# A change to a kernel

A Trainium2 kernel in raw Bass. Each change is traced through the code before it is run; then its result is given, and at the end why.

## The inputs

From the reference program:

~~~python
kernel_name = 'mk_recurrent_d1_jaxref_r4_699e76'
~~~

The reference program's inputs, by name, type and shape:

~~~text
L0_attn_x: float32 [4, 512, 512]
L0_attn_wq: float32 [2048, 512]
L0_attn_wk: float32 [512, 512]
L0_attn_wv: float32 [512, 512]
L0_attn_wo: float32 [512, 2048]
L0_ffn_gate_w: float32 [512, 1536]
L0_ffn_up_w: float32 [512, 1536]
L0_ffn_down_w: float32 [1536, 512]
L0_ffn_gate_scale: float32 [1536]
L0_ffn_up_scale: float32 [1536]
L0_ffn_down_scale: float32 [512]
~~~

## The kernel

This version passes the check below. Parts that the changes do not touch are left out, as marked.

~~~python
from contextlib import ExitStack
import concourse.bass as bass
from concourse import mybir
F32 = mybir.dt.float32
F32R = mybir.dt.float32r
I32 = mybir.dt.int32
ALU = mybir.AluOpType
ACT = mybir.ActivationFunctionType
P = 128
NB, S, D = 4, 512, 512
H, HKV, DH = 16, 4, 128
FF = 1536
EPS = 1e-5
KT = D // P
TT = S // P
MT = FF // P
NG = HKV
HG = H // HKV
PT = 2 + HG
ROT = DH // 2
BLOCKS = [(i, j) for i in range(TT) for j in range(i + 1)]
NBL = len(BLOCKS)
# ... lines 23 to 28 stand in the diff
F8_SCALE = 1.5 * 2.0**20
F8_FLOOR = 1.5 * 2.0**14
def attention_mlp_kernel(nc, x_nat, x_t, attn_w, out_w, mlp_w, scales, rope_tab, decay_tab, ident_in, out):
    ctx = ExitStack()
    with ctx:
        sem = lambda name: ctx.enter_context(nc.semaphore(name))
        def sb(name, shape, dt=F32, scope=ctx):
            return scope.enter_context(nc.sbuf_tensor(name, shape, dt))
        xn_dram = nc.dram_tensor("xn_split", (NB, P, 2, KT, S), F32, kind="Internal").ap()
        g_dram = nc.dram_tensor("mlp_gate", (KT, P, NB * S), F32, kind="Internal").ap()
# ... lines 39 to 61 stand in the diff
        mv = sb("mv", [P, TT, 2], scope=mlp)
        rs = sb("rs", [P, 6, TT], scope=mlp)
        rstd = sb("rstd", [P, NB, TT], scope=mlp)
        nmr = sb("nmr", [P, NB, TT], scope=mlp)
        mlp.close()
# ... lines 67 to 91 stand in the diff
                return xn0[:, part, k, :]
            return xn123[:, tb - 1, part, k, :]
        x_in = [sem("x_in0"), sem("x_in1")]; w_in = [sem("w_in0"), sem("w_in1")]; const_in = sem("const_in"); ident_sem = sem("ident_sem")
        stats_d = sem("stats_d"); var_d = sem("var_d"); pow_c = sem("pow_c"); pow_d = sem("pow_d"); newton = sem("newton")
        rstd_d = sem("rstd_d")
        normed = sem("normed"); ln_t = sem("ln_t"); ln_hi = sem("ln_hi"); ln_lo = sem("ln_lo")
        k_exp = sem("k_exp"); k_made = sem("k_made"); k_added = sem("k_added"); w_ready = sem("w_ready")
        gu_done = sem("gu_done"); silu_d = sem("silu_d"); f_d = sem("f_d"); f_hi = sem("f_hi"); f_lo = sem("f_lo")
        down_d = sem("down_d"); gate_d = sem("gate_d"); gate_out = [sem("gate_out0"), sem("gate_out1")]; xn_out = sem("xn_out")
        aw_in = sem("aw_in"); aw_hi = sem("aw_hi"); aw_lo = sem("aw_lo")
# ... lines 102 to 114 stand in the diff
                with eng.Fori(0, NB - 1) as b:
                    step(g * NB + b, g, b, b + 1, False, False, False)
                step(g * NB + (NB - 1), g, NB - 1, 0, True, False, False)
            g = NG - 1
            group_start(g)
            with eng.Fori(0, NB - 1) as b:
# ... lines 121 to 123 left out
        def _(sp):
            def load_x(tb):
                sp.dma_start(x_sb[:, tb % 2], x_nat[tb]).then_inc(x_in[tb % 2], 16)
            def load_w(m):
                if m >= 2:
                    sp.wait_ge(w_ready, m - 1)
                half = 3 * KT * P
                sp.dma_start(stage[:, (m % 2) * half:(m % 2 + 1) * half], mlp_w[m]).then_inc(w_in[m % 2], 16)
            def spill_xn(tb):
# ... lines 133 to 152 stand in the diff
            spill_xn(3)
            def load_aw(g):
                sp.dma_start(stage[:], attn_w[g]).then_inc(aw_in, 16)
            def store_gates(tb):
                for d in range(KT):
# ... lines 158 to 174 stand in the diff
                sp.wait_ge(ow_lo, g * HG + HG)
                sp.dma_start(stage[:], attn_w[g + 1]).then_inc(aw_in, 16)
            def step(n, g, b, b_next, edge, final, last):
                if not last:
                    sp.wait_ge(proj_d, n * PT + PT)
                    sp.dma_start(xn0[:].bitcast(F32), xn_dram[b_next]).then_inc(xn_in, 16)
                if edge:
                    sp.wait_ge(decayed, n * NBL + NBL)
                    sp.dma_start(decay[:], decay_tab[g + 1]).then_inc(decay_in, 16)
                    sp.wait_ge(aw_lo, g * PT + 2 * PT)
                    sp.dma_start(stage[:, 0:HG * D], out_w[g + 1]).then_inc(ow_in, 16)
                if final:
                    def load_fin(u):
                        sp.dma_start(fin_in[:, u % 2, 0, :], x_t[u, :, bass.ts(b, S)]).then_inc(fin_ld[u % 2], 16)
                        sp.dma_start(fin_in[:, u % 2, 1, :], g_dram[u, :, bass.ts(b, S)]).then_inc(fin_ld[u % 2], 16)
                    load_fin(0)
                    load_fin(1)
                    for u in range(KT):
                        sp.wait_ge(fin_d, b * KT + u + 1)
                        sp.dma_start(out[u, :, bass.ts(b, S)], fin[:, u % 2, :]).then_inc(stored[u % 2], 16)
                        if u + 2 < KT:
                            load_fin(u + 2)
            run_steps(sp, group_start, step)
            for parity in range(2):
                sp.wait_ge(stored[parity], 8 * KT * NB)
        @block.scalar
        def _(act):
# ... lines 202 to 216 stand in the diff
                    act.wait_ge(f_d, tb * MT + m - 1)
                act.activation(sg[:, m % 2, :], gu_ps[(2 * m) % 3][:], ACT.Silu,
# ... lines 219 to 236 stand in the diff
                norm(TT + m)
# ... lines 238 to 244 stand in the diff
            def ow_split_hi(g):
                act.wait_ge(ow_in, g * 16 + 16)
                for h in range(HG):
                    act.copy(ow[:, 0, h, :], stage[:, bass.ts(h, D)]).then_inc(ow_hi, 1)
            act.wait_ge(w_ready, MT)
            act.wait_ge(ln_t, NB * TT)
            for t in range(PT):
                aw_split_hi(0, t)
            with act.Fori(1, NB) as tb:
# ... lines 254 to 263 stand in the diff
                act.wait_ge(qk_sum, n * QK + r + 1)
# ... lines 265 to 271 stand in the diff
                    act.wait_ge(vt_d, n)
                act.copy(vt_sb[:], proj_ps[1][:]).then_inc(vt_copied, 1)
            def v_round(n):
                act.wait_ge(vt_d, n + 1)
# ... lines 276 to 289 stand in the diff
                    act.wait_ge(out_d, n * KT)
                act.copy(o_r[:, 0, :, bass.ts(i, P)],
                         o_ps[i % 2][:].rearrange("p (h c) -> p h c", h=HG)).then_inc(o_hi, 1)
            def score_round(n, t):
                act.wait_ge(decayed, n * NBL + t + 1)
                if t >= SRING:
                    act.wait_ge(pv_d, n * NBL + t - SRING + 1)
                elif t == 0:
# ... lines 298 to 319 stand in the diff
        def _(dve):
            def mean_var(tb):
                dve.wait_ge(x_in[tb % 2], 16 * (tb // 2 + 1))
                if tb >= 1:
                    dve.wait_ge(rstd_d, tb)
                for j in range(TT):
                    dve.bn_stats(stats[:, j, :], x_sb[:, tb % 2, j, :]).then_inc(stats_d, 1)
# ... lines 327 to 330 left out
                dve.tensor_scalar(rs[:, 0, :], mv[:, :, 1], EPS, None, ALU.add).then_inc(var_d, 1)
            def inv_std(tb):
                dve.wait_ge(pow_d, tb + 1)
                c = 9 * tb + 4
                dve.tensor_tensor(rs[:, 3, :], rs[:, 2, :], rs[:, 2, :], ALU.mult).then_inc(newton, 1)
                dve.wait_ge(newton, c + 1)
                dve.tensor_tensor(rs[:, 4, :], rs[:, 3, :], rs[:, 0, :], ALU.mult).then_inc(newton, 1)
                dve.wait_ge(newton, c + 2)
                dve.tensor_scalar(rs[:, 5, :], rs[:, 4, :], -0.5, 1.5, ALU.mult, ALU.add).then_inc(newton, 1)
                dve.wait_ge(newton, c + 3)
                dve.tensor_tensor(rstd[:, tb, :], rs[:, 5, :], rs[:, 2, :], ALU.mult).then_inc(newton, 1)
                dve.wait_ge(newton, c + 4)
                dve.tensor_tensor(rs[:, 3, :], mv[:, :, 0], rstd[:, tb, :], ALU.mult).then_inc(newton, 1)
                dve.wait_ge(newton, c + 5)
                dve.tensor_scalar(nmr[:, tb, :], rs[:, 3, :], -1.0, None, ALU.mult).then_inc(rstd_d, 1)
            def norm_lo(i):
                tb, j = divmod(i, TT)
                dve.wait_ge(ln_hi, i + 1)
# ... lines 349 to 371 stand in the diff
                dve.wait_ge(silu_d, tb * MT + m + 1)
                if m >= 2 or not (isinstance(tb, int) and tb == 0):
                    dve.wait_ge(f_lo, tb * MT + m - 1)
                dve.scalar_tensor_tensor(out=fz[:, m % 2, :], in0=gu_ps[(2 * m + 1) % 3][:],
# ... lines 376 to 400 stand in the diff
                dve.wait_ge(aw_hi, g * PT + t + 1)
                dve.tensor_tensor(aw[:, 1, t, :, :],
                                  stage[:, bass.ts(t, KT * P)].rearrange("p (k c) -> p k c", k=KT),
                                  aw[:, 0, t, :, :].bitcast(F32), ALU.subtract).then_inc(aw_lo, 1)
            def ow_split_lo(g):
                for h in range(HG):
                    dve.wait_ge(ow_hi, g * HG + h + 1)
                    dve.tensor_tensor(ow[:, 1, h, :], stage[:, bass.ts(h, D)],
                                      ow[:, 0, h, :].bitcast(F32), ALU.subtract).then_inc(ow_lo, 1)
            for t in range(PT):
                aw_split_lo(0, t)
            with dve.Fori(1, NB) as tb:
# ... lines 413 to 446 stand in the diff
                if t >= TRING:
                    dve.wait_ge(s_lo, n * NBL + t - TRING + 1)
                elif t == 0:
                    if_later(dve, n, lambda: dve.wait_ge(s_lo, n * NBL))
                dve.tensor_tensor(s_sb[:, t % TRING, :, :], sc_ps[t % TRING][:].rearrange("p (h c) -> p h c", h=HG),
                                  decay[:, i - j, :, :], ALU.mult).then_inc(decayed, 1)
            def o_rest(n, i):
                dve.wait_ge(o_hi, n * TT + i + 1)
                dve.tensor_tensor(o_r[:, 1, :, bass.ts(i, P)], o_ps[i % 2][:].rearrange("p (h c) -> p h c", h=HG),
# ... lines 456 to 462 stand in the diff
                dve.wait_ge(fin_ld[u % 2], b * 64 + (u // 2 + 1) * 32)
                dve.tensor_tensor(fin_in[:, u % 2, 1, :], acc[:, b, u, :], fin_in[:, u % 2, 1, :],
                                  ALU.mult).then_inc(fin_p, 1)
                dve.wait_ge(fin_p, b * KT + u + 1)
                if u >= 2:
                    dve.wait_ge(stored[u % 2], (b * (KT // 2) + u // 2) * 16)
                else:
                    if_later(dve, b, lambda: dve.wait_ge(stored[u % 2], b * (KT // 2) * 16))
# ... lines 471 to 481 stand in the diff
                if not last:
                    rotate(n + 1, 0)
                for i in range(TT):
# ... lines 485 to 499 stand in the diff
            run_steps(dve, lambda g: None, step)
        @block.gpsimd
        def _(pool):
            pool.memset(rs[:, 1, :], -0.5).then_inc(pow_c, 1)
            pool.wait_ge(pow_c, 1)
            def power(tb):
                pool.wait_ge(var_d, tb + 1)
                if tb >= 1:
                    pool.wait_ge(rstd_d, tb)
                pool.tensor_tensor(rs[:, 2, :], rs[:, 0, :], rs[:, 1, :], ALU.pow).then_inc(pow_d, 1)
            half = 3 * KT * P
# ... lines 511 to 520 stand in the diff
            power(1)
            w_add(1)
            for m in range(MT):
                if m + 2 < MT:
                    w_add(m + 2)
                if m % TT == 1 and m // TT + 2 < NB:
                    power(m // TT + 2)
                fuse_rest(0, m)
            with pool.Fori(1, NB) as tb:
# ... lines 530 to 562 stand in the diff
            def products(dst, pairs, start=True, stop=True):
                for x, (a, b) in enumerate(pairs):
                    last = pe.matmul(dst, a, b, start=start and x == 0, stop=stop and x == len(pairs) - 1)
# ... lines 566 to 575 stand in the diff
                first = isinstance(tb, int) and tb == 0
                if not first or q >= 3:
                    was = q - 3
                    pe.wait_ge(f_d if was % 2 else silu_d, tb * MT + was // 2 + 1)
                products(gu_ps[q % 3][:], [(gu_w[:, m, s, k, :], xn_tb(tb, part, k))
# ... lines 581 to 590 stand in the diff
            for i in range(TT):
                ln_transpose(i)
            pe.wait_ge(ln_lo, TT)
            for m in range(MT):
                pe.wait_ge(w_ready, m + 1)
# ... lines 596 to 612 stand in the diff
                if g_edge is not None:
# ... lines 614 to 628 stand in the diff
                    pe.wait_ge(v_lo, n)
                for j in range(TT):
                    last = pe.transpose(vt_ps[:, bass.ts(j, P)], vt_sb[:, bass.ts(j, P)], ident[:])
                last.then_inc(vt_d, 1)
            def projections(n, g_edge=None, skip_first=False):
                for tile in range(skip_first, PT):
                    project(n, tile, g_edge)
                    if tile == 3:
                        transpose_v(n)
            def scores(n, t):
                i, j = BLOCKS[t]
                if t >= TRING:
# ... lines 641 to 647 stand in the diff
                i, j = BLOCKS[t]
                if t == 0:
                    pe.wait_ge(v_lo, n + 1)
                if j == 0:
                    if i >= 2:
                        pe.wait_ge(o_lo, n * TT + i - 1)
                    elif i == 0:
                        if_later(pe, n, lambda: pe.wait_ge(o_lo, n * TT))
                pe.wait_ge(s_lo, n * NBL + t + 1)
# ... lines 657 to 671 stand in the diff
                        project(n + 1, 0, g_edge)
                    if t >= LAG:
                        times_v(n, t - LAG)
                if not last:
                    projections(n + 1, g_edge, skip_first=True)
# ... lines 677 to 687 stand in the diff
        wait()
def _constants():
    import numpy as np
    f = np.float32
    inv = f(1.0) / np.power(f(10000.0), np.arange(0, DH, 2, dtype=f) / f(DH)).astype(f)
    angle = (np.arange(S, dtype=f)[:, None] * inv[None, :]).astype(f).T.astype(np.float64)
    cos, sin = np.cos(angle), np.sin(angle)
    rope = np.stack([np.concatenate([cos, cos]), np.concatenate([-sin, sin])], axis=1).astype(f)
# ... lines 696 to 699 left out
    decay = table.reshape(NG, HG, P, TT, P).transpose(0, 2, 3, 1, 4).astype(f)
    return rope, np.ascontiguousarray(decay), np.eye(P, dtype=f)
def kernel(L0_attn_x, L0_attn_wq, L0_attn_wk, L0_attn_wv, L0_attn_wo, L0_ffn_gate_w, L0_ffn_up_w, L0_ffn_down_w,
# ... lines 703 to 708 left out
    x_nat = c(x.reshape(NB, TT, P, D).transpose(0, 2, 1, 3))
    x_t = c(x.reshape(NB * S, KT, P).transpose(1, 2, 0))
    wq = np.asarray(L0_attn_wq).reshape(NG, HG, DH, KT, P)
    wk = np.asarray(L0_attn_wk).reshape(NG, 1, DH, KT, P)
    wv = np.asarray(L0_attn_wv).reshape(NG, 1, DH, KT, P)
    attn_w = c(np.concatenate([wk, wv, wq], axis=1).transpose(0, 4, 1, 3, 2).reshape(NG, P, PT * KT * P))
    out_w = c(np.asarray(L0_attn_wo).reshape(D, NG, HG, P).transpose(1, 3, 2, 0).reshape(NG, P, HG * D))
# ... lines 716 to 720 left out
    rope, decay, ident = _constants()
    arrays = {"x_nat": x_nat, "x_t": x_t, "attn_w": attn_w, "out_w": out_w, "mlp_w": mlp_w, "scales": scales,
              "rope": rope, "decay": decay, "ident": ident}
    nc = bacc.Bacc("TRN2", target_bir_lowering=False, num_devices=1)
    args = [nc.dram_tensor(f"in_{k}", a.shape, F32, kind="ExternalInput").ap() for k, a in arrays.items()]
    out = nc.dram_tensor("out_t", (KT, P, NB * S), F32, kind="ExternalOutput").ap()
# ... lines 727 to 729 left out
    return got.reshape(D, NB, S).transpose(1, 2, 0)
~~~

## The check

Each version is built for the chip and then run in the instruction-level simulator with its race detector on. The run must end, and the outputs must be finite and agree with the reference within bounds. A version can fail by a data race, a semaphore race, a deadlock, NaN or inf, wrong values, a read of memory that it has not written, or a refusal by the build. The simulator fills memory that was never written with NaN and refuses most reads of bytes that still belong to an earlier tile.

## Change 1, to the kernel above

~~~diff
--- before.py
+++ after.py
@@ -23,6 +23,10 @@
 LAST = [max(t for t, (i, _) in enumerate(BLOCKS) if i == q) for q in range(TT)]
 LAG = 3
 SRING = 4
+HEAD = 3
+RRING = 3
+FLAG = 2
+FRING = FLAG + 1
 TRING = 3
 QK = 1 + HG
 EXP_MASK = 0x7F800000
@@ -39,23 +43,21 @@
         ident = sb("ident", [P, P])
         xn0 = sb("xn0", [P, 2, KT, S], F32R)
         stage = sb("stage", [P, PT * KT * P])
-        base = nc.sbuf_base
         early = ExitStack()
         x_sb = sb("x_sb", [P, 2, TT, D], scope=early)
-        xn_sb = sb("xn_sb", [P, 2, D], scope=early)
-        magic = sb("magic", [P, 3 * KT * P], scope=early)
-        nc_top_early = nc.sbuf_base
+        magic = sb("magic", [P, 2, 3 * KT * P], scope=early)
+        early_end = nc.sbuf_base
         early.close()
         aw = sb("aw", [P, 2, PT, KT, P], F32R)
-        pad = nc_top_early - nc.sbuf_base
-        if pad > 0:
-            sb("pad", [P, pad // 4])
+        rope = sb("rope", [P, 2, S])
+        assert nc.sbuf_base <= early_end
+        sb("rest_of_early", [P, max(early_end - nc.sbuf_base, 4) // 4])
         mlp = ExitStack()
         xn123 = sb("xn123", [P, NB - 1, 2, KT, S], F32R, scope=mlp)
         gu_w = sb("gu_w", [P, MT, 3, KT, P], F32R, scope=mlp)
         sg = sb("sg", [P, 2, S], scope=mlp)
         fz = sb("fz", [P, 2, S], scope=mlp)
-        fsplit = sb("fsplit", [P, 3, 2, S], F32R, scope=mlp)
+        fsplit = sb("fsplit", [P, FRING, 2, S], F32R, scope=mlp)
         gout = sb("gout", [P, 2, S], scope=mlp)
         scale_sb = sb("scale_sb", [P, 2 * MT + KT], scope=mlp)
         stats = sb("stats", [P, TT, 6], scope=mlp)
@@ -67,25 +69,24 @@
         q_r = sb("q_r", [P, 2, HG, S], F32R)
         k_r = sb("k_r", [P, 2, S], F32R)
         v_r = sb("v_r", [P, 2, TT, DH], F32R)
-        rot1 = sb("rot1", [P, 2, S])
-        rot2 = sb("rot2", [P, 2, S])
+        ow = sb("ow", [P, 2, HG, D], F32R)
+        s_sb = sb("s_sb", [P, TRING, HG, P])
         vt_sb = sb("vt_sb", [P, S])
-        rope = sb("rope", [P, 2, S])
-        ow = sb("ow", [P, 2, HG, D], F32R)
+        acc = sb("acc", [P, NB, KT, S])
         o_r = sb("o_r", [P, 2, HG, S], F32R)
-        s_sb = sb("s_sb", [P, TRING, HG, P])
         s_r = sb("s_r", [P, SRING, 2, HG, P], F32R)
         decay = sb("decay", [P, TT, HG, P])
-        acc = sb("acc", [P, NB, KT, S])
+        rot1 = sb("rot1", [P, RRING, S])
+        rot2 = sb("rot2", [P, RRING, S])
         fin_in = sb("fin_in", [P, 2, 2, S])
         fin = sb("fin", [P, 2, S])
         bank = [ctx.enter_context(nc.psum_tensor(f"bank{i}", [P, 512], F32)) for i in range(8)]
         down_ps = bank[0:4]
         gu_ps = bank[4:7]
-        ln_ps = bank[7]
         sc_ps = bank[0:3]
         o_ps = [bank[3], bank[6]]
-        proj_ps = bank[4:6]
+        proj_ps = [bank[4], bank[5], bank[0], bank[1], bank[2], bank[4]]
+        out_ps = [bank[5], bank[0], bank[4], bank[5]]
         vt_ps = bank[7]
         def xn_tb(tb, part, k):
             if isinstance(tb, int) and tb == 0:
@@ -102,13 +103,15 @@
         ow_in = sem("ow_in"); ow_hi = sem("ow_hi"); ow_lo = sem("ow_lo")
         rope_in = sem("rope_in"); decay_in = sem("decay_in"); xn_in = sem("xn_in")
         zeroed = sem("zeroed")
-        proj_d = sem("proj_d"); rot_d = sem("rot_d"); qk_sum = sem("qk_sum"); qk_hi = sem("qk_hi"); qk_lo = sem("qk_lo")
+        proj_d = sem("proj_d"); turned = sem("turned"); rot_d = sem("rot_d"); qk_sum = sem("qk_sum"); qk_hi = sem("qk_hi"); qk_lo = sem("qk_lo")
         vt_copied = sem("vt_copied"); vt_d = sem("vt_d"); v_hi = sem("v_hi"); v_lo = sem("v_lo")
         score_d = sem("score_d"); decayed = sem("decayed"); s_hi = sem("s_hi"); s_lo = sem("s_lo")
         pv_d = sem("pv_d"); o_hi = sem("o_hi"); o_lo = sem("o_lo")
         out_d = sem("out_d"); acc_d = sem("acc_d")
         fin_ld = [sem("fin_ld0"), sem("fin_ld1")]; fin_p = sem("fin_p"); fin_d = sem("fin_d"); stored = [sem("stored0"), sem("stored1")]
         block = ctx.enter_context(nc.Block())
+        def ln_ps(i):
+            return down_ps[i] if i < TT else bank[7]
         def run_steps(eng, group_start, step):
             with eng.Fori(0, NG - 1) as g:
                 group_start(g)
@@ -133,20 +136,24 @@
                 sp.wait_ge(ln_lo, TT * (tb + 1))
                 src = xn0[:] if tb == 0 else xn123[:, tb - 1]
                 sp.dma_start(xn_dram[tb], src.bitcast(F32)).then_inc(xn_out, 16)
+            for parity in range(2):
+                sp.sem_inc(gate_out[parity], 16)
             load_x(0)
             sp.dma_start(ident[:], ident_in).then_inc(ident_sem, 16)
             load_w(0)
             load_w(1)
             load_x(1)
             sp.dma_start(scale_sb[:], scales).then_inc(const_in, 16)
-            spill_xn(0)
-            sp.wait_ge(normed, TT)
+            sp.wait_ge(ln_t, TT)
             load_x(2)
             for m in range(2, MT):
                 load_w(m)
-                if m == 6:
-                    sp.wait_ge(normed, 2 * TT)
+                if m == 2:
+                    spill_xn(0)
+                if m == 5:
+                    sp.wait_ge(ln_t, 2 * TT)
                     load_x(3)
+                if m == 7:
                     spill_xn(1)
                 if m == 10:
                     spill_xn(2)
@@ -158,17 +165,19 @@
                     sp.wait_ge(gate_d, tb * KT + d + 1)
                     sp.dma_start(g_dram[d, :, bass.ts(tb, S)], gout[:, d % 2, :]).then_inc(gate_out[d % 2], 16)
             sp.wait_ge(w_ready, MT)
+            sp.wait_ge(ln_t, NB * TT)
             load_aw(0)
+            sp.dma_start(rope[:], rope_tab).then_inc(rope_in, 16)
             store_gates(0)
             with sp.Fori(1, NB) as tb:
                 store_gates(tb)
-            sp.dma_start(rope[:], rope_tab).then_inc(rope_in, 16)
+            sp.wait_ge(down_d, NB * MT)
             sp.dma_start(decay[:], decay_tab[0]).then_inc(decay_in, 16)
             sp.wait_ge(aw_lo, PT)
             sp.dma_start(stage[:, 0:HG * D], out_w[0]).then_inc(ow_in, 16)
             sp.wait_ge(xn_out, 16 * NB)
             for parity in range(2):
-                sp.wait_ge(gate_out[parity], 8 * KT * NB)
+                sp.wait_ge(gate_out[parity], 8 * KT * NB + 16)
             def group_start(g):
                 if isinstance(g, int) and g == NG - 1:
                     return
@@ -202,15 +211,13 @@
             def norm(i):
                 tb, j = divmod(i, TT)
                 act.wait_ge(rstd_d, tb + 1)
-                if i >= 2:
-                    act.wait_ge(ln_t, i - 1)
-                act.activation(xn_sb[:, i % 2, :], x_sb[:, tb % 2, j, :], ACT.Identity,
+                act.activation(x_sb[:, tb % 2, j, :], x_sb[:, tb % 2, j, :], ACT.Identity,
                                bias=nmr[:, tb, j:j + 1], scale=rstd[:, tb, j:j + 1]).then_inc(normed, 1)
             def norm_hi(i):
                 tb, j = divmod(i, TT)
                 act.wait_ge(ln_t, i + 1)
                 dst = xn0[:, 0, :, bass.ts(j, P)] if tb == 0 else xn123[:, tb - 1, 0, :, bass.ts(j, P)]
-                act.copy(dst, ln_ps[:].rearrange("p (k c) -> p k c", k=KT)).then_inc(ln_hi, 1)
+                act.copy(dst, ln_ps(i)[:].rearrange("p (k c) -> p k c", k=KT)).then_inc(ln_hi, 1)
             def silu_gate(tb, m):
                 act.wait_ge(gu_done, tb * (2 * MT) + 2 * m + 1)
                 if m >= 2 or not (isinstance(tb, int) and tb == 0):
@@ -219,18 +226,18 @@
                                scale=scale_sb[:, m:m + 1]).then_inc(silu_d, 1)
             def fuse_hi(tb, m):
                 act.wait_ge(f_d, tb * MT + m + 1)
-                if m >= 3 or not (isinstance(tb, int) and tb == 0):
-                    act.wait_ge(down_d, tb * MT + m - 2)
-                act.copy(fsplit[:, m % 3, 0, :], fz[:, m % 2, :]).then_inc(f_hi, 1)
+                if m >= FRING or not (isinstance(tb, int) and tb == 0):
+                    act.wait_ge(down_d, tb * MT + m - FRING + 1)
+                act.copy(fsplit[:, m % FRING, 0, :], fz[:, m % 2, :]).then_inc(f_hi, 1)
             def gates(tb):
                 act.wait_ge(down_d, tb * MT + MT)
                 for d in range(KT):
-                    if d >= 2 or not (isinstance(tb, int) and tb == 0):
-                        act.wait_ge(gate_out[d % 2], (tb * (KT // 2) + d // 2) * 16)
+                    act.wait_ge(gate_out[d % 2], (tb * (KT // 2) + d // 2 + 1) * 16)
                     act.activation(gout[:, d % 2, :], down_ps[d][:], ACT.Silu,
                                    scale=scale_sb[:, 2 * MT + d:2 * MT + d + 1]).then_inc(gate_d, 1)
             for i in range(TT):
                 norm(i)
+            for i in range(TT):
                 norm_hi(i)
             act.wait_ge(const_in, 16)
             for m in range(MT):
@@ -238,7 +245,6 @@
                 silu_gate(0, m)
                 fuse_hi(0, m)
                 norm_hi(TT + m)
-            gates(0)
             def aw_split_hi(g, t):
                 act.wait_ge(aw_in, g * 16 + 16)
                 act.copy(aw[:, 0, t, :, :], stage[:, bass.ts(t, KT * P)]).then_inc(aw_hi, 1)
@@ -254,10 +260,9 @@
                 for m in range(MT):
                     silu_gate(tb, m)
                     fuse_hi(tb, m)
-                gates(tb)
-            act.wait_ge(down_d, NB * MT)
-            for parity in range(2):
-                act.wait_ge(gate_out[parity], 8 * KT * NB)
+                    if m == FLAG - 1:
+                        gates(tb - 1)
+            gates(NB - 1)
             act.wait_ge(xn_out, 16 * NB)
             def qk_round(n, r):
                 first = isinstance(n, int) and n == 0
@@ -265,7 +270,18 @@
                 if not first:
                     act.wait_ge(score_d, n * NBL)
                 dst = k_r[:, 0, :] if r == 0 else q_r[:, 0, r - 1, :]
-                act.copy(dst, rot1[:, r % 2, :]).then_inc(qk_hi, 1)
+                act.copy(dst, rot1[:, r % RRING, :]).then_inc(qk_hi, 1)
+            def turn(n, r):
+                first = isinstance(n, int) and n == 0
+                tile = 0 if r == 0 else r + 1
+                ps = proj_ps[tile]
+                act.wait_ge(proj_d, n * PT + tile + 1)
+                if r >= RRING:
+                    act.wait_ge(qk_sum, n * QK + r - RRING + 1)
+                elif r == 0 and not first:
+                    act.wait_ge(qk_sum, n * QK)
+                act.copy(rot2[0:ROT, r % RRING, :], ps[ROT:, :])
+                act.copy(rot2[ROT:, r % RRING, :], ps[0:ROT, :]).then_inc(turned, 1)
             def copy_vt(n):
                 act.wait_ge(proj_d, n * PT + 2)
                 if not (isinstance(n, int) and n == 0):
@@ -276,14 +292,17 @@
                 if not (isinstance(n, int) and n == 0):
                     act.wait_ge(pv_d, n * NBL)
                 act.copy(v_r[:, 0, :, :], vt_ps[:].rearrange("p (t e) -> p t e", t=TT)).then_inc(v_hi, 1)
-            def projections(n, early=lambda: None):
-                early()
+            def projections(n):
                 copy_vt(n)
+                turn(n, 1)
                 qk_round(n, 0)
+                turn(n, 2)
                 qk_round(n, 1)
                 v_round(n)
-                for r in range(2, QK):
-                    qk_round(n, r)
+                for r in range(3, QK):
+                    turn(n, r)
+                    qk_round(n, r - 1)
+                qk_round(n, QK - 1)
             def o_round(n, i):
                 act.wait_ge(pv_d, n * NBL + LAST[i] + 1)
                 if not (isinstance(n, int) and n == 0) and i == 0:
@@ -298,22 +317,30 @@
                     if_later(act, n, lambda: act.wait_ge(pv_d, n * NBL))
                 act.copy(s_r[:, t % SRING, 0, :, :], s_sb[:, t % TRING, :, :]).then_inc(s_hi, 1)
             def step(n, g, b, b_next, edge, final, last):
-                for t in range(NBL):
+                for t in range(HEAD, NBL):
                     score_round(n, t)
-                    if edge and 1 <= t <= PT:
-                        aw_split_hi(g + 1, t - 1)
+                    if edge and t < NBL - 1:
+                        aw_split_hi(g + 1, t - HEAD)
                     for i in range(TT):
                         if t == LAST[i] + LAG + 1:
                             o_round(n, i)
+                if not last:
+                    turn(n + 1, 0)
                 for i in range(TT):
                     if LAST[i] + LAG + 1 >= NBL:
                         o_round(n, i)
-                if not last:
-                    projections(n + 1)
+                if last:
+                    return
+                projections(n + 1)
+                for t in range(HEAD):
+                    score_round(n + 1, t)
                 if edge:
                     act.wait_ge(out_d, n * KT + KT)
                     ow_split_hi(g + 1)
+            turn(0, 0)
             projections(0)
+            for t in range(HEAD):
+                score_round(0, t)
             ow_split_hi(0)
             run_steps(act, lambda g: None, step)
         @block.vector
@@ -349,23 +376,23 @@
                 parts = xn0 if tb == 0 else xn123[:, tb - 1]
                 hi = parts[:, 0, :, bass.ts(j, P)]
                 lo = parts[:, 1, :, bass.ts(j, P)]
-                dve.tensor_tensor(lo, ln_ps[:].rearrange("p (k c) -> p k c", k=KT), hi.bitcast(F32),
+                dve.tensor_tensor(lo, ln_ps(i)[:].rearrange("p (k c) -> p k c", k=KT), hi.bitcast(F32),
                                   ALU.subtract).then_inc(ln_lo, 1)
             half = 3 * KT * P
             def w_magic(m):
                 raw = stage[:, (m % 2) * half:(m % 2 + 1) * half]
                 dve.wait_ge(w_in[m % 2], 16 * (m // 2 + 1))
-                if m >= 1:
-                    dve.wait_ge(w_ready, m)
-                dve.tensor_scalar(magic[:].bitcast(I32), raw.bitcast(I32), EXP_MASK, None,
+                if m >= 2:
+                    dve.wait_ge(w_ready, m - 1)
+                dve.tensor_scalar(magic[:, m % 2, :].bitcast(I32), raw.bitcast(I32), EXP_MASK, None,
                                   ALU.bitwise_and).then_inc(k_exp, 1)
                 dve.wait_ge(k_exp, m + 1)
-                dve.tensor_scalar(magic[:], magic[:], F8_SCALE, F8_FLOOR, ALU.mult, ALU.max).then_inc(k_made, 1)
+                dve.tensor_scalar(magic[:, m % 2, :], magic[:, m % 2, :], F8_SCALE, F8_FLOOR, ALU.mult, ALU.max).then_inc(k_made, 1)
             def w_round(m):
                 raw = stage[:, (m % 2) * half:(m % 2 + 1) * half]
                 dve.wait_ge(k_added, m + 1)
                 dve.tensor_tensor(gu_w[:, m, :, :, :], raw.rearrange("p (a k c) -> p a k c", a=3, k=KT),
-                                  magic[:].rearrange("p (a k c) -> p a k c", a=3, k=KT),
+                                  magic[:, m % 2, :].rearrange("p (a k c) -> p a k c", a=3, k=KT),
                                   ALU.subtract).then_inc(w_ready, 1)
             def fuse(tb, m):
                 dve.wait_ge(gu_done, tb * (2 * MT) + 2 * m + 2)
@@ -376,25 +403,24 @@
                                          scalar=scale_sb[:, MT + m:MT + m + 1], in1=sg[:, m % 2, :],
                                          op0=ALU.mult, op1=ALU.mult).then_inc(f_d, 1)
             mean_var(0)
+            inv_std(0)
             w_magic(0)
-            inv_std(0)
+            w_magic(1)
+            for i in range(TT):
+                norm_lo(i)
             w_round(0)
             mean_var(1)
-            for i in range(TT):
-                norm_lo(i)
-            w_magic(1)
             inv_std(1)
-            w_round(1)
             dve.wait_ge(const_in, 16)
             for m in range(MT):
+                if m + 1 < MT:
+                    w_round(m + 1)
                 if m + 2 < MT:
                     w_magic(m + 2)
+                fuse(0, m)
+                norm_lo(TT + m)
                 if m % TT == 1 and m // TT + 2 < NB:
                     mean_var(m // TT + 2)
-                fuse(0, m)
-                norm_lo(TT + m)
-                if m + 2 < MT:
-                    w_round(m + 2)
                 if m % TT == 2 and m // TT + 2 < NB:
                     inv_std(m // TT + 2)
             def aw_split_lo(g, t):
@@ -413,34 +439,37 @@
                 for m in range(MT):
                     fuse(tb, m)
             dve.wait_ge(down_d, NB * MT)
-            for parity in range(2):
-                dve.wait_ge(gate_out[parity], 8 * KT * NB)
             dve.wait_ge(xn_out, 16 * NB)
             dve.wait_ge(rope_in, 16)
             def rotate(n, r):
                 first = isinstance(n, int) and n == 0
                 tile = 0 if r == 0 else r + 1
-                ps = proj_ps[tile % 2]
-                dve.wait_ge(proj_d, n * PT + tile + 1)
-                if r >= 2:
-                    dve.wait_ge(qk_lo, n * QK + r - 1)
+                dve.wait_ge(turned, n * QK + r + 1)
+                if r >= RRING:
+                    dve.wait_ge(qk_lo, n * QK + r - RRING + 1)
                 elif r == 0 and not first:
                     dve.wait_ge(qk_lo, n * QK)
-                dve.tensor_tensor(rot1[:, r % 2, :], ps[:], rope[:, 0, :], ALU.mult)
-                dve.tensor_tensor(rot2[0:ROT, r % 2, :], ps[ROT:, :], rope[0:ROT, 1, :], ALU.mult)
-                dve.tensor_tensor(rot2[ROT:, r % 2, :], ps[0:ROT, :], rope[ROT:, 1, :], ALU.mult).then_inc(rot_d, 1)
+                dve.tensor_tensor(rot1[:, r % RRING, :], proj_ps[tile][:], rope[:, 0, :], ALU.mult)
+                dve.tensor_tensor(rot2[:, r % RRING, :], rot2[:, r % RRING, :], rope[:, 1, :],
+                                  ALU.mult).then_inc(rot_d, 1)
+            def qk_rest(n, r):
+                dve.wait_ge(qk_hi, n * QK + r + 1)
+                dst, hi = (k_r[:, 1, :], k_r[:, 0, :]) if r == 0 else (q_r[:, 1, r - 1, :], q_r[:, 0, r - 1, :])
+                dve.tensor_tensor(dst, rot1[:, r % RRING, :], hi.bitcast(F32), ALU.subtract).then_inc(qk_lo, 1)
             def v_rest(n):
                 dve.wait_ge(v_hi, n + 1)
                 dve.tensor_tensor(v_r[:, 1, :, :], vt_ps[:].rearrange("p (t e) -> p t e", t=TT),
                                   v_r[:, 0, :, :].bitcast(F32), ALU.subtract).then_inc(v_lo, 1)
-            def projections(n, skip_first=False):
-                if not skip_first:
-                    rotate(n, 0)
+            def projections(n):
                 rotate(n, 1)
+                qk_rest(n, 0)
                 rotate(n, 2)
+                qk_rest(n, 1)
                 v_rest(n)
                 for r in range(3, QK):
                     rotate(n, r)
+                    qk_rest(n, r - 1)
+                qk_rest(n, QK - 1)
             def decay_block(n, t):
                 i, j = BLOCKS[t]
                 dve.wait_ge(score_d, n * NBL + t + 1)
@@ -456,7 +485,7 @@
                                   o_r[:, 0, :, bass.ts(i, P)].bitcast(F32), ALU.subtract).then_inc(o_lo, 1)
             def accumulate(n, b, u):
                 dve.wait_ge(out_d, n * KT + u + 1)
-                dve.tensor_tensor(acc[:, b, u, :], proj_ps[u % 2][:], acc[:, b, u, :], ALU.add).then_inc(acc_d, 1)
+                dve.tensor_tensor(acc[:, b, u, :], out_ps[u][:], acc[:, b, u, :], ALU.add).then_inc(acc_d, 1)
             def finish(n, b, u):
                 accumulate(n, b, u)
                 dve.wait_ge(acc_d, n * KT + KT + u + 1)
@@ -471,11 +500,10 @@
                 dve.tensor_tensor(fin[:, u % 2, :], fin_in[:, u % 2, 1, :], fin_in[:, u % 2, 0, :],
                                   ALU.add).then_inc(fin_d, 1)
             def step(n, g, b, b_next, edge, final, last):
-                dve.wait_ge(decay_in, g * 16 + 16)
-                for t in range(NBL):
+                for t in range(HEAD, NBL):
                     decay_block(n, t)
-                    if edge and 1 <= t <= PT:
-                        aw_split_lo(g + 1, t - 1)
+                    if edge and t < NBL - 1:
+                        aw_split_lo(g + 1, t - HEAD)
                     for i in range(TT):
                         if t == LAST[i] + LAG + 1:
                             o_rest(n, i)
@@ -485,15 +513,24 @@
                     if LAST[i] + LAG + 1 >= NBL:
                         o_rest(n, i)
                 if not last:
-                    projections(n + 1, skip_first=True)
+                    projections(n + 1)
                 for u in range(KT):
+                    if u == KT - 1 and not last:
+                        if edge:
+                            dve.wait_ge(decay_in, g * 16 + 32)
+                        for t in range(HEAD):
+                            decay_block(n + 1, t)
                     if final:
                         finish(n, b, u)
                     else:
                         accumulate(n, b, u)
                 if edge:
                     ow_split_lo(g + 1)
+            rotate(0, 0)
             projections(0)
+            dve.wait_ge(decay_in, 16)
+            for t in range(HEAD):
+                decay_block(0, t)
             dve.wait_ge(zeroed, 1)
             dve.sem_inc(acc_d, KT)
             ow_split_lo(0)
@@ -511,10 +548,10 @@
             def w_add(m):
                 raw = stage[:, (m % 2) * half:(m % 2 + 1) * half]
                 pool.wait_ge(k_made, m + 1)
-                pool.tensor_tensor(raw, raw, magic[:], ALU.add).then_inc(k_added, 1)
+                pool.tensor_tensor(raw, raw, magic[:, m % 2, :], ALU.add).then_inc(k_added, 1)
             def fuse_rest(tb, m):
                 pool.wait_ge(f_hi, tb * MT + m + 1)
-                pool.tensor_tensor(fsplit[:, m % 3, 1, :], fz[:, m % 2, :], fsplit[:, m % 3, 0, :].bitcast(F32),
+                pool.tensor_tensor(fsplit[:, m % FRING, 1, :], fz[:, m % 2, :], fsplit[:, m % FRING, 0, :].bitcast(F32),
                                    ALU.subtract).then_inc(f_lo, 1)
             power(0)
             w_add(0)
@@ -530,33 +567,27 @@
                 for m in range(MT):
                     fuse_rest(tb, m)
             pool.wait_ge(down_d, NB * MT)
-            for parity in range(2):
-                pool.wait_ge(gate_out[parity], 8 * KT * NB)
-            pool.wait_ge(xn_out, 16 * NB)
-            def qk_add(n, r):
-                pool.wait_ge(rot_d, n * QK + r + 1)
-                pool.tensor_tensor(rot1[:, r % 2, :], rot1[:, r % 2, :], rot2[:, r % 2, :], ALU.add).then_inc(qk_sum, 1)
-            def qk_rest(n, r):
-                pool.wait_ge(qk_hi, n * QK + r + 1)
-                dst, hi = (k_r[:, 1, :], k_r[:, 0, :]) if r == 0 else (q_r[:, 1, r - 1, :], q_r[:, 0, r - 1, :])
-                pool.tensor_tensor(dst, rot1[:, r % 2, :], hi.bitcast(F32), ALU.subtract).then_inc(qk_lo, 1)
+            pool.memset(acc[:], 0.0).then_inc(zeroed, 1)
             def projections(n):
-                qk_add(n, 0)
-                for r in range(1, QK):
-                    qk_add(n, r)
-                    qk_rest(n, r - 1)
-                qk_rest(n, QK - 1)
+                for r in range(QK):
+                    pool.wait_ge(rot_d, n * QK + r + 1)
+                    pool.tensor_tensor(rot1[:, r % RRING, :], rot1[:, r % RRING, :], rot2[:, r % RRING, :],
+                                       ALU.add).then_inc(qk_sum, 1)
             def score_rest(n, t):
                 pool.wait_ge(s_hi, n * NBL + t + 1)
                 pool.tensor_tensor(s_r[:, t % SRING, 1, :, :], s_sb[:, t % TRING, :, :],
                                    s_r[:, t % SRING, 0, :, :].bitcast(F32), ALU.subtract).then_inc(s_lo, 1)
             def step(n, g, b, b_next, edge, final, last):
-                for t in range(NBL):
+                for t in range(HEAD, NBL):
                     score_rest(n, t)
-                if not last:
-                    projections(n + 1)
+                if last:
+                    return
+                projections(n + 1)
+                for t in range(HEAD):
+                    score_rest(n + 1, t)
             projections(0)
-            pool.memset(acc[:], 0.0).then_inc(zeroed, 1)
+            for t in range(HEAD):
+                score_rest(0, t)
             run_steps(pool, lambda g: None, step)
         @block.tensor
         def _(pe):
@@ -566,10 +597,10 @@
                 return last
             def ln_transpose(i):
                 pe.wait_ge(normed, i + 1)
-                if i >= 1:
+                if i > TT:
                     pe.wait_ge(ln_lo, i)
                 for k in range(KT):
-                    last = pe.transpose(ln_ps[:, bass.ts(k, P)], xn_sb[:, i % 2, bass.ts(k, P)], ident[:])
+                    last = pe.transpose(ln_ps(i)[:, bass.ts(k, P)], x_sb[:, i // TT % 2, i % TT, bass.ts(k, P)], ident[:])
                 last.then_inc(ln_t, 1)
             def gate_up(tb, m, s):
                 q = 2 * m + s
@@ -581,10 +612,12 @@
                                            for part in range(2) for k in range(KT)]).then_inc(gu_done, 1)
             def down(tb, m):
                 pe.wait_ge(f_lo, tb * MT + m + 1)
-                if m == 0 and not (isinstance(tb, int) and tb == 0):
+                if m == 0 and isinstance(tb, int) and tb == 0:
+                    pe.wait_ge(ln_lo, TT)
+                elif m == 0:
                     pe.wait_ge(gate_d, tb * KT)
                 for d in range(KT):
-                    last = products(down_ps[d][:], [(gu_w[:, m, 2, d, :], fsplit[:, m % 3, part, :]) for part in range(2)],
+                    last = products(down_ps[d][:], [(gu_w[:, m, 2, d, :], fsplit[:, m % FRING, part, :]) for part in range(2)],
                                     start=(m == 0), stop=(m == MT - 1))
                 last.then_inc(down_d, 1)
             pe.wait_ge(ident_sem, 16)
@@ -596,17 +629,16 @@
                 gate_up(0, m, 0)
                 gate_up(0, m, 1)
                 ln_transpose(TT + m)
-                if m >= 1:
-                    down(0, m - 1)
-            down(0, MT - 1)
-            pe.wait_ge(ln_lo, NB * TT)
+                if m >= FLAG:
+                    down(0, m - FLAG)
             with pe.Fori(1, NB) as tb:
                 for m in range(MT):
                     gate_up(tb, m, 0)
                     gate_up(tb, m, 1)
-                    if m >= 1:
-                        down(tb, m - 1)
-                down(tb, MT - 1)
+                    if m >= FLAG:
+                        down(tb, m - FLAG)
+                    else:
+                        down(tb - 1, m - FLAG + MT)
             SPLIT = [(0, 0), (0, 1), (1, 0)]
             def project(n, tile, g_edge=None):
                 first = isinstance(n, int) and n == 0
@@ -614,15 +646,14 @@
                     pe.wait_ge(aw_lo, g_edge * PT + tile + 1)
                 if tile == 0 and not first:
                     pe.wait_ge(xn_in, n * 16)
-                if tile < 2:
-                    if not first:
-                        pe.wait_ge(acc_d, (n - 1) * KT + 3 + tile)
-                elif tile == 3:
-                    pe.wait_ge(vt_copied, n + 1)
-                else:
-                    pe.wait_ge(rot_d, n * QK + max(tile - 2, 1))
-                products(proj_ps[tile % 2][:], [(aw[:, a, tile, k, :], xn0[:, c, k, :])
-                                                for a, c in SPLIT for k in range(KT)]).then_inc(proj_d, 1)
+                if tile < 2 and not first:
+                    pe.wait_ge(acc_d, (n - 1) * KT + 3 + tile)
+                elif 2 <= tile < PT - 1 and not first:
+                    pe.wait_ge(decayed, n * NBL)
+                elif tile == PT - 1:
+                    pe.wait_ge(rot_d, n * QK + 1)
+                products(proj_ps[tile][:], [(aw[:, a, tile, k, :], xn0[:, c, k, :])
+                                            for a, c in SPLIT for k in range(KT)]).then_inc(proj_d, 1)
             def transpose_v(n):
                 pe.wait_ge(vt_copied, n + 1)
                 if not (isinstance(n, int) and n == 0):
@@ -641,7 +672,7 @@
                     pe.wait_ge(decayed, n * NBL + t - TRING + 1)
                 elif t == 0:
                     pe.wait_ge(qk_lo, n * QK + QK)
-                    if_later(pe, n, lambda: pe.wait_ge(decayed, n * NBL))
+                    if_later(pe, n, lambda: pe.wait_ge(acc_d, n * KT + 2))
                 products(sc_ps[t % TRING][:], [(k_r[:, a, bass.ts(j, P)], q_r[:, c, :, bass.ts(i, P)])
                                                for a, c in SPLIT]).then_inc(score_d, 1)
             def times_v(n, t):
@@ -657,15 +688,21 @@
                 products(o_ps[i % 2][:], [(v_r[:, a, j, :], s_r[:, t % SRING, c, :, :]) for a, c in SPLIT],
                          start=(j == 0), stop=(j == i)).then_inc(pv_d, 1)
             def out_projection(n, g, u, last):
-                if u >= 2 or last:
-                    pe.wait_ge(acc_d, n * KT + KT + u - 1)
+                if u == 0:
+                    pe.wait_ge(acc_d, n * KT + KT) if last else pe.wait_ge(vt_copied, n + 2)
+                elif u == 1:
+                    if not last:
+                        pe.wait_ge(rot_d, n * QK + QK + 2)
+                elif u == 2:
+                    if not last:
+                        pe.wait_ge(rot_d, n * QK + 2 * QK)
                 else:
-                    pe.wait_ge(rot_d, n * QK + 2 * QK + u - 1)
-                products(proj_ps[u % 2][:], [(ow[:, a, h, bass.ts(u, P)], o_r[:, c, h, :])
-                                             for h in range(HG) for a, c in SPLIT]).then_inc(out_d, 1)
+                    pe.wait_ge(acc_d, n * KT + KT + 1)
+                products(out_ps[u][:], [(ow[:, a, h, bass.ts(u, P)], o_r[:, c, h, :])
+                                        for h in range(HG) for a, c in SPLIT]).then_inc(out_d, 1)
             def step(n, g, b, b_next, edge, final, last):
                 g_edge = g + 1 if edge else None
-                for t in range(NBL + LAG):
+                for t in range(HEAD, NBL + LAG):
                     if t < NBL:
                         scores(n, t)
                     if t == NBL and not last:
@@ -677,11 +714,21 @@
                 pe.wait_ge(o_lo, n * TT + TT)
                 pe.wait_ge(ow_lo, g * HG + HG)
                 for u in range(KT):
+                    if u == KT - 1 and not last:
+                        for t in range(HEAD):
+                            scores(n + 1, t)
                     out_projection(n, g, u, last)
+            pe.wait_ge(f_d, NB * MT - 1)
+            project(0, 0, 0)
+            for m in range(MT - FLAG, MT):
+                down(NB - 1, m)
             pe.wait_ge(silu_d, NB * MT)
             pe.wait_ge(f_d, NB * MT)
-            projections(0, 0)
+            project(0, 1, 0)
             pe.wait_ge(gate_d, NB * KT)
+            projections(0, 0, skip_first=2)
+            for t in range(HEAD):
+                scores(0, t)
             run_steps(pe, lambda g: None, step)
 def if_later(eng, n, wait):
     if not isinstance(n, int) or n > 0:
~~~

### Trace

1. Hunks in order.
 - Ring constants HEAD, RRING and FRING all equal 3; FLAG is 2.
 - SBUF: `xn_sb` goes, `magic` gets two slots, `rope` moves over the early region, and the attention tensors are reordered.
 - PSUM: `ln_ps(i)`, `proj_ps` (banks 4,5,0,1,2,4) and `out_ps` (5,0,4,5) are remapped.
 - `turned` is new; `gate_out` starts at 16.
 - SP: waits move to `ln_t`, spills are reordered, and rope and decay load earlier or later.
 - ScalarE: in-place norm, deferred gates, `turn`, head score rounds.
 - VectorE: reordered prologue, `qk_rest`, head decay blocks.
 - GpSimd: earlier memset, only the add left in projections.
 - TensorE: down lags by 2, a wait on `ln_lo` 16 goes, and three scores of n+1 come before the last out-projection.

2. Space. The early region is 16384 + 12288 = 28672 B; `aw` 24576 + `rope` 4096 = 28672, so the assert holds at equality. Common part: 512 + 16384 + 12288 + 28672 + 4 plus padding, about 57.9 KB. The MLP scope is 147920 B and attention 147456 B. Both totals are near 205.8 KB, against about 208 KiB usable. More than 5 KiB is free.

3. Overlays, as offsets in the MLP scope: `xn123` 0–49152, `gu_w` –122880, `sg` –126976, `fz` –131072, `fsplit` –143360, `gout` –147456. In attention, `q_r` to `vt_sb` end at 49152. `acc`, `o_r`, `s_r` and `decay` fill `gu_w` exactly. `rot1` covers `sg` and fz[0]; `rot2` covers fz[1] and fsplit[0]; `fin_in` covers fsplit[1..2]; `fin` covers `gout`. GpSimd dropped its `xn_out` and `gate_out` waits. It writes only acc, rot1 and s_r, all behind `down_d` 48. ScalarE and VectorE keep `xn_out`. `fin` is written after `fin_ld`, which SP issues only after the final `gate_out` waits. `rope` and `aw` follow `w_ready` 12 and `ln_t` 16.

4. Does the 16 on `gate_out` make a wait ambiguous? The first gate waits for 16, which only `sp.sem_inc` can supply, because the first store needs `gate_d`. At d=2 it waits for 32, the d=0 store. Each parity ends at 8*4*4+16 = 144, as written. The Trainium skill's DMA page advises a semaphore that is 0 at first DMA use; this one is not. Its page explains increments as additions, and all values stay multiples of 16. A residual doubt stays with the build.

5. In-place norm. `bn_stats` precedes `rstd_d`, which ScalarE awaits. `load_x(2)` waits `ln_t` 4 and `load_x(3)` waits `ln_t` 8. Transposes 0–3 use banks 0–3; number 4 opens bank 7; from 5 on `ln_lo` i is awaited. `down(0, 0)` waits `ln_lo` 4 before reusing banks 0–3.

6. MLP prologue cycle? VectorE does magic 0 and 1, then round 0, mean_var(1) and inv_std(1). GpSimd does power(0), add 0, power(1), add 1. These agree. At m=1 GpSimd waits in power(2) for mean_var(2), after `norm_lo(5)`, which needs transpose 5, itself waiting for `normed` 6 and `ln_lo` 5. At SP m=5, `ln_t` 8 needs transpose 7, issued at TensorE m=3 with `w_ready` 4. Load 6 is first wanted at VectorE m=4, so no cycle. `magic` slot m%2 waits `w_ready` m-1, the end of its previous use.

7. Removed `pe.wait_ge(ln_lo, NB * TT)`. Transpose 15 waits only for 15. Who orders the last low part before gate_up of tb=3? Its first wait is `f_d` 35, an increment from tb=2, queued on VectorE after `norm_lo(15)`. The skill calls VectorE strict FIFO with a drain before the next op. Gate_up of tb=1 needs only 8. Ordered.

8. Deferred down. For tb=1: down(0,10) follows gate_up(1,0), and down(0,11) follows gate_up(1,1). `fuse_hi(1,0)` waits 12-3+1 = 10 and `fuse_hi(1,1)` waits 11; both are already issued. `gates(0)` waits 12, then down(1,0) waits `gate_d` 4. At the tail, `project(0,0,0)` writes bank 4, last q=21, read at `f_d` 47, the value awaited. Bank 5 (q=22) waits `silu_d` 48. Banks 0–2 wait `gate_d` 16.

9. Rotation. `turn` reads PSUM by ScalarE, then `turned` lets VectorE read the same bank, so there is no collision. The multiply takes rot2 and rope, both starting at partition 0. The halves match the old signs. Slot reuse: r=3 waits `qk_sum` n*5+1 and `qk_lo` n*5+1; r=0 waits all of the previous step.

10. Banks with n=1. Project(1,0) waits `acc_d` 3, met by the initial 4. For general n, the value (n-1)*4+3 is u=2 of step n-2, the bank 4 reader, and tile 1 takes u=3, bank 5. Tiles 2–4 wait `decayed` n*10; tile 5 waits for rotate 0, which read bank 4. Out u=0 waits `vt_copied` n+2 (bank 5), u=1 `rot_d` for r=1 (bank 0), u=2 all five (bank 4), u=3 `acc_d` n*4+5 (u=0, bank 5). On the last step, u=0 waits all earlier accumulates, and times_v(9) already awaited every `s_lo`, so bank 0 is read out.

11. Head scores of n+1 wait `qk_lo` (n+1)*5+5, covering the readers of banks 0, 1 and 2, and `acc_d` (n+1)*4+2, which is the u=1 accumulate from bank 0. VectorE issues acc 0, 1, 2, decay 0–2, acc 3; TensorE issues out 0, 1, 2, scores 0–2, out 3. The orders match. ScalarE's head waits `pv_d` (n+1)*10, finished earlier.

12. Edge steps. The splits run at t=3..8, six tiles. Score 3 of step n is issued after all projections of n, so `aw` is free. Head decay waits `decay_in` g*16+32, loaded after `decayed` n*10+10. ScalarE's `ow` split waits `out_d` n*4+4, which needs nothing from ScalarE beyond its earlier work.

13. Turn(n+1,0) before `o_round(3)`: project(n+1,0) sits at t=10 on TensorE, before times_v(7), so `turned` does not wait on o_round. `xn_in` comes from SP after `proj_d` n*6+6; in final steps SP first finishes the prior step's `fin_d`, which does not depend on this step. No cycle.

14. Weighing. No fault found. The riskiest new access is the head scores into bank 0 between out-projections, closed by `pe.wait_ge(acc_d, n * KT + 2)` together with the `qk_lo` wait. The preloaded DMA semaphore leaves some doubt. The forecast is a pass.

Verdict before the run: it passes the check (chance of passing: 82 in 100).

### Result

The version passed the check.

## Why change 1 passed

A near version deadlocked:

~~~text
DeadlockException: Deadlock detected!
simulate(): machine quiescent with 40 timeline(s) still parked — deadlock:
  core 0 I-1459: parked on SemWait { wait: SyncWait { sync_type: semaphore, id: 121, ant_name: Some("silu_d"), wait_mode: sem_ge_reg, wait_value: None, wait_reg: Some("DVE_tmp_1456") }, receive_overhead_ns: 11 }
  core 0 I-2358: parked on SemWait { wait: SyncWait { sync_type: semaphore, id: 123, ant_name: Some("f_hi"), wait_mode: sem_ge_reg, wait_value: None, wait_reg: Some("Pool_tmp_2355") }, receive_overhead_ns: 35 }
[cut]
~~~

From that version to this one:

~~~diff
--- before.py
+++ after.py
@@ -137,4 +137,6 @@
                 src = xn0[:] if tb == 0 else xn123[:, tb - 1]
                 sp.dma_start(xn_dram[tb], src.bitcast(F32)).then_inc(xn_out, 16)
+            for parity in range(2):
+                sp.sem_inc(gate_out[parity], 16)
             load_x(0)
             sp.dma_start(ident[:], ident_in).then_inc(ident_sem, 16)
@@ -176,5 +178,5 @@
             sp.wait_ge(xn_out, 16 * NB)
             for parity in range(2):
-                sp.wait_ge(gate_out[parity], 8 * KT * NB)
+                sp.wait_ge(gate_out[parity], 8 * KT * NB + 16)
             def group_start(g):
                 if isinstance(g, int) and g == NG - 1:
@@ -443,5 +445,5 @@
                 first = isinstance(n, int) and n == 0
                 tile = 0 if r == 0 else r + 1
-                dve.wait_ge(proj_d, n * PT + tile + 1)
+                dve.wait_ge(turned, n * QK + r + 1)
                 if r >= RRING:
                     dve.wait_ge(qk_lo, n * QK + r - RRING + 1)
@@ -449,5 +451,4 @@
                     dve.wait_ge(qk_lo, n * QK)
                 dve.tensor_tensor(rot1[:, r % RRING, :], proj_ps[tile][:], rope[:, 0, :], ALU.mult)
-                dve.wait_ge(turned, n * QK + r + 1)
                 dve.tensor_tensor(rot2[:, r % RRING, :], rot2[:, r % RRING, :], rope[:, 1, :],
                                   ALU.mult).then_inc(rot_d, 1)
@@ -652,5 +653,4 @@
                 elif tile == PT - 1:
                     pe.wait_ge(rot_d, n * QK + 1)
-                    pe.wait_ge(turned, n * QK + 1)
                 products(proj_ps[tile][:], [(aw[:, a, tile, k, :], xn0[:, c, k, :])
                                             for a, c in SPLIT for k in range(KT)]).then_inc(proj_d, 1)
@@ -694,9 +694,7 @@
                     if not last:
                         pe.wait_ge(rot_d, n * QK + QK + 2)
-                        pe.wait_ge(turned, n * QK + QK + 2)
                 elif u == 2:
                     if not last:
                         pe.wait_ge(rot_d, n * QK + 2 * QK)
-                        pe.wait_ge(turned, n * QK + 2 * QK)
                 else:
                     pe.wait_ge(acc_d, n * KT + KT + 1)
~~~

The riskiest place is the new wait in `gates`: `act.wait_ge(gate_out[d % 2], (tb * (KT // 2) + d // 2 + 1) * 16)`. For tb=0, d=0 it asks for 16. The only store increments come from `store_gates`, which first waits `gate_d` 1, and ScalarE raises that only after this wait. The cycle is broken by `sp.sem_inc(gate_out[parity], 16)`, placed first. At d=2 the value 32 then means the d=0 store, and SP's closing wait becomes 144.

The near version has the same `gates` wait but no `sem_inc`. ScalarE runs `gates(0)` at tb=1 after m=1 (`m == FLAG - 1`) and stops at its first `gate_out` wait. The message agrees: VectorE is parked on `silu_d` and GpSimd on `f_hi`, both with register values, so in a loop. At tb=1, m=2 these would be `fuse` and `fuse_rest`, likely the two instructions named. The ScalarE wait itself is not in the part shown. The rule comes from the code: a wait cannot be met by an increment that lies behind it.

In the first kernel, `gates` skipped the wait for d < 2 at tb=0 and had no +1.

The trace in hindsight. The forecast was right. Step 4 decided it: it saw that the first gate waits for 16, "which only `sp.sem_inc` can supply", exactly what the near version lacked. Its totals recount: 8*4*4+16 = 144. Step 7 rests partly on VectorE's drain, which the Trainium skill says is no data-visibility fence; `f_d` 35 is an increment on a VectorE compute instruction queued after `norm_lo(15)`, and TensorE waits for it, so the order stands. The run settles step 4's doubt about the build accepting a preloaded DMA semaphore, in the simulator only; the chip was not run.

To carry over. When a change makes a buffer-reuse wait unconditional with a shifted count, compute its first value and find an increment that does not lie behind that wait; then check that every later wait on the semaphore carries the same offset.
